# A change to a kernel

A Trainium2 kernel in raw Bass for eight cores. Each change is traced through the code before it is run; then its result is given, and at the end why.

## The inputs

From the reference program:

~~~python
kernel_name = 'mk_recurrent_d1_jaxref_1024_afed31'
def setup_inputs(seed: int = 0):
    np.random.seed(seed)
    _w = jnp.asarray
    def _L0_attn_setup():
        import jax, jax.numpy as jnp
        import numpy as np
        EMBED_DIM = 1024
        VALUE_DIM = 2048
        NUM_HEADS = 8
        KEY_DIM = EMBED_DIM // NUM_HEADS
        HEAD_DIM = VALUE_DIM // NUM_HEADS
        EPS = 1e-05
        B, S = (2, 2048)
        def _xavier(k, shape, gain):
            a = gain * np.sqrt(6.0 / (shape[0] + shape[1]))
            return jax.random.uniform(k, shape, jnp.float32, -a, a)
        def _rel_pos(slen):
            lin = jnp.linspace(0.0, 1.0, KEY_DIM // 2)
            angle = jnp.repeat(1.0 / 10000.0 ** lin, 2)
            decay = jnp.log1p(-2.0 ** (-5.0 - jnp.arange(NUM_HEADS, dtype=jnp.float32)))
            idx = jnp.arange(slen, dtype=jnp.float32)
            sin = jnp.sin(idx[:, None] * angle[None, :])
            cos = jnp.cos(idx[:, None] * angle[None, :])
            diff = idx[:, None] - idx[None, :]
            m = jnp.where(diff[None] >= 0, jnp.exp(diff[None] * decay[:, None, None]), 0.0)
            m = m / jnp.sqrt(m.sum(-1, keepdims=True))
            return (sin, cos, m)
        def _rotate_every_two(x):
            x1 = x[..., ::2]
            x2 = x[..., 1::2]
            return jnp.stack((-x2, x1), axis=-1).reshape(x.shape)
        key = jax.random.key(seed)
        ks = jax.random.split(key, 6)
        g = 2.0 ** (-2.5)
        return {'x': jax.random.normal(ks[0], (B, S, EMBED_DIM), jnp.float32), 'wq': _xavier(ks[1], (EMBED_DIM, EMBED_DIM), g), 'wk': _xavier(ks[2], (EMBED_DIM, EMBED_DIM), g), 'wv': _xavier(ks[3], (EMBED_DIM, VALUE_DIM), g), 'wg': _xavier(ks[4], (EMBED_DIM, VALUE_DIM), g), 'wo': _xavier(ks[5], (VALUE_DIM, EMBED_DIM), 1.0)}
    _L0_attn_in = _L0_attn_setup()
    def _L0_ffn_setup():
        import jax, jax.numpy as jnp
        import numpy as np
        INT8_MAX = 127.0
        def _absmax_scale(x, axes):
            amax = jnp.max(jnp.abs(x), axis=axes, keepdims=True)
            return jnp.maximum(amax, 1e-12) / INT8_MAX
        key = jax.random.key(seed)
        k1, k2 = jax.random.split(key)
        lhs = jax.random.normal(k1, (4, 8192, 1024), dtype=jnp.float32)
        rhs = jax.random.normal(k2, (1024, 1024), dtype=jnp.float32)
        return {'lhs': lhs, 'rhs': rhs}
    _L0_ffn_in = _L0_ffn_setup()
    _d = {
        "L0_attn_x": _L0_attn_in["x"],
        "L0_attn_wq": _L0_attn_in["wq"],
        "L0_attn_wk": _L0_attn_in["wk"],
        "L0_attn_wv": _L0_attn_in["wv"],
        "L0_attn_wg": _L0_attn_in["wg"],
        "L0_attn_wo": _L0_attn_in["wo"],
        "L0_ffn_rhs": _L0_ffn_in["rhs"],
    }
    _x0 = _d["L0_attn_x"]
    _d["L0_attn_x"] = jax.random.normal(jax.random.fold_in(jax.random.key(seed), 1), (8, 2048, 1024), dtype=_x0.dtype)
    del _x0
    return _d
~~~

## The kernel

This version passes the check below. Parts that the changes do not touch are left out, as marked.

~~~python
import numpy as np
import ml_dtypes
import concourse.bass as bass
import concourse.mybir as mybir
from concourse.bass_utils import run_bass_kernel_spmd
F32 = mybir.dt.float32
BF16 = mybir.dt.bfloat16
U8 = mybir.dt.uint8
AF = mybir.ActivationFunctionType
ALU = mybir.AluOpType
AX = mybir.AxisListType
NCORES = 8
S = 2048
D = 1024
H = 8
NT = 16
NC = 8
NU = 32
MAGIC = 12582912.0
EPS = 1e-5
VW = 264
R0 = 5
X0 = R0 + NC
NXF = 6
_TABLES = None
def _host_tables():
# ... lines 27 to 30 left out
    theta = 10000.0 ** (-m_idx / 63.0)
    t_idx = np.arange(S, dtype=np.float64)
    ang = theta[:, None] * t_idx[None, :]
    cos = np.concatenate([np.cos(ang), np.cos(ang)], axis=0)
    sin = np.concatenate([-np.sin(ang), np.sin(ang)], axis=0)
    d_h = 1.0 - 2.0 ** (-5.0 - np.arange(H, dtype=np.float64))
    msum = (1.0 - d_h[:, None] ** (t_idx[None, :] + 1.0)) / (1.0 - d_h[:, None])
    j = np.arange(128, dtype=np.float64)
    i = np.arange(256, dtype=np.float64)
    msk = np.zeros((128, H, 384), dtype=np.float64)
    for h in range(H):
        msk[:, h, 0:256] = np.where(i[None, :] >= j[:, None], d_h[h] ** (-j[:, None]), 0.0)
        msk[:, h, 256:384] = np.where(j[None, :] >= j[:, None], d_h[h] ** (-(128.0 + j[:, None])), 0.0)
    msk *= 128.0 ** -0.5
    btab = (d_h[:, None] ** (1024.0 - t_idx[None, :])) * 128.0 ** -0.5
    arel = d_h[:, None] ** (t_idx[None, :] % 256.0) / np.sqrt(msum)
    wtab = 1.0 / arel ** 2
    def by_tile(a):
        return a.reshape(H, NT, 128).transpose(2, 0, 1).reshape(128, H * NT)
    cols = np.concatenate([by_tile(btab), by_tile(wtab)], axis=1)
    _TABLES = dict(
        cs=np.ascontiguousarray(np.concatenate([cos, sin], axis=1).astype(ml_dtypes.bfloat16)),
        msk=np.ascontiguousarray(msk.reshape(128, H * 384).astype(ml_dtypes.bfloat16)),
        cols=np.ascontiguousarray(cols.astype(np.float32)),
        ident=np.eye(128, dtype=np.float32),
        identb=np.eye(128, dtype=np.float32).astype(ml_dtypes.bfloat16))
    return _TABLES
D_H = [1.0 - 2.0 ** (-5.0 - h) for h in range(H)]
def rhs_block(u):
    return u - R0 if R0 <= u < R0 + NC else None
def x_rows(u):
    return u - X0 if X0 <= u < X0 + NT else None
def transposes_in_order():
    uses = [("x", i) for i in range(4)]
    for u in range(NU):
        if u >= 1:
            uses.append(("k", u - 1))
        if u < 3:
            uses += [("x", 4 * u + 4), ("x", 4 * u + 5), ("x", 4 * u + 6)]
        if u >= 2:
            uses.append(("z", u - 2))
        if u < 3:
            uses.append(("x", 4 * u + 7))
        if rhs_block(u - 1) is not None:
            uses.append(("r", rhs_block(u - 1)))
    uses += [("q", 0), ("k", NU - 1), ("q", 1), ("z", NU - 2), ("q", 2), ("q", 3), ("z", NU - 1)]
    uses += [("q", i) for i in range(4, NT)]
    return uses
T_USES = transposes_in_order()
T_AT = {use: n for n, use in enumerate(T_USES)}
T_DVE = {use: sum(1 for k, _ in T_USES[:n + 1] if k == "k") for n, use in enumerate(T_USES)}
T_ACT = {use: n + 1 - T_DVE[use] for n, use in enumerate(T_USES)}
STAGED = [("x", i) for i in range(NT)] + [("r", n) for n in range(NC)] + [("q", i) for i in range(NT)]
def build_nc():
    nc = bass.Bass("TRN2", target_bir_lowering=False)
    d_x = nc.dram_tensor("x_tm", [S, D], F32, kind="ExternalInput").ap()
    d_wqk = nc.dram_tensor("wqk", [H, 128, 2048], F32, kind="ExternalInput").ap()
    d_wvg = nc.dram_tensor("wvg", [H, 128, 4096], F32, kind="ExternalInput").ap()
    d_wo = nc.dram_tensor("wo", [2 * D, D], F32, kind="ExternalInput").ap()
    d_rhsT = nc.dram_tensor("rhsT", [D, D], F32, kind="ExternalInput").ap()
    d_cs = nc.dram_tensor("cs_in", [128, 2 * S], BF16, kind="ExternalInput").ap()
    d_msk = nc.dram_tensor("msk_in", [128, H * 384], BF16, kind="ExternalInput").ap()
    d_cols = nc.dram_tensor("cols_in", [128, 2 * H * NT], F32, kind="ExternalInput").ap()
    d_id = nc.dram_tensor("ident", [128, 128], F32, kind="ExternalInput").ap()
    d_idb = nc.dram_tensor("identb", [128, 128], BF16, kind="ExternalInput").ap()
    d_out = nc.dram_tensor("out", [S, D], F32, kind="ExternalOutput").ap()
    def sb(name, cols, dtype):
        return nc.alloc_sbuf_tensor(name, [128, cols], dtype).ap()
# ... lines 99 to 103 left out
    sw_r = sb("sw_r", 4096, U8)
    rq = sb("rq", 8 * 1024, BF16)
    rsb = sb("rsb", 1024, F32)
    msk = sb("msk", H * 384, BF16)
    cols = sb("cols", 2 * H * NT, F32)
    t1 = sb("t1", 1024, BF16)
    qkr = sb("qkr", 2048, BF16)
    kts = sb("kts", 1024, BF16)
    vt = sb("vt", 8 * VW, BF16)
    gs = sb("gs", 2048, BF16)
    scb = sb("scb", 768, BF16)
    zs = sb("zs", 2048, BF16)
    stb = sb("stb", 2 * VW, BF16)
    sqj = sb("sqj", 256, BF16)
    xs = sb("xs", 2048, F32)
# ... lines 119 to 152 left out
    hlf = sm[:, 112:128]
# ... lines 154 to 157 left out
    ssq = ep[:, 0:8]
    wcl = ep[:, 8:16]
    ycl = ep[:, 16:24]
    fcl = ep[:, 24:32]
    ps_p = [nc.alloc_psum_tensor(f"psP{k}", [128, 512], F32).ap() for k in range(2)]
    ps_o = [nc.alloc_psum_tensor(f"psO{k}", [128, 512], F32).ap() for k in range(3)]
    ps_c = nc.alloc_psum_tensor("psC", [128, 512], F32).ap()
    ps_s = nc.alloc_psum_tensor("psS", [128, 512], F32).ap()
    ps_t = nc.alloc_psum_tensor("psT", [128, 1024], BF16).ap()
# ... lines 167 to 181 left out
    s_cF = sem("scores_filled")
    s_oF = sem("out_filled")
    s_sF = sem("state_filled")
# ... lines 185 to 189 left out
    s_sq = sem("squares")
    s_st = sem("state_copied")
# ... lines 192 to 198 left out
    s_cM = sem("scores_masked")
    s_w = sem("floor_done")
    s_z = sem("z_tile")
# ... lines 202 to 210 left out
    s_f = sem("rms_factor")
    s_fot = sem("out_tile")
    def sync(s):
# ... lines 214 to 216 left out
        for i in range(4, 8):
            s.dma_start(out=x0[:, i, :], in_=d_x[128 * i:128 * i + 128, :]).then_inc(s_x0[i], 16)
        s.dma_start(out=msk[:, :], in_=d_msk).then_inc(s_msk, 16)
        for i in range(8, NT):
            s.dma_start(out=x0[:, i, :], in_=d_x[128 * i:128 * i + 128, :]).then_inc(s_x0[i], 16)
        for u in range(NU):
# ... lines 223 to 236 left out
            if u == 28:
                s.wait_ge(s_fill, 6 * 28)
                for i in range(3):
                    s.dma_start(out=xf[:, i, :], in_=d_x[128 * i:128 * i + 128, :]).then_inc(s_xf[i], 16)
        s.wait_ge(s_fill, 6 * NU)
        for i in range(3, NXF):
            s.dma_start(out=xf[:, i, :], in_=d_x[128 * i:128 * i + 128, :]).then_inc(s_xf[i], 16)
# ... lines 244 to 255 left out
    def gpsimd(g):
        npl = [0]
        def step(ins):
            npl[0] += 1
            ins.then_inc(s_p, 1)
        def rstd(i):
            g.wait_ge(s_bn, i + 1)
            step(g.tensor_scalar(rsd[:, i:i + 1], mv[:, 2 * i + 1:2 * i + 2], EPS, None, ALU.add))
            g.wait_ge(s_p, npl[0])
            g.tensor_tensor(rsd[:, i:i + 1], rsd[:, i:i + 1], hlf[:, 0:1], ALU.pow).then_inc(s_rs, 1)
        def factor(n):
            c = (2 * n) % 8
            g.wait_ge(s_w, 2 * n + 2)
            step(g.tensor_tensor(ycl[:, c:c + 2], wcl[:, c:c + 2], ssq[:, c:c + 2], ALU.add))
            g.wait_ge(s_p, npl[0])
            g.tensor_tensor(fcl[:, c:c + 2], ycl[:, c:c + 2], hlf[:, 0:2], ALU.pow).then_inc(s_f, 1)
        g.dma_start(out=wqk[0], in_=d_wqk[0].rearrange("p (c f) -> p c f", c=8)).then_inc(s_wqk[0], 16)
        g.dma_start(out=wvg[0], in_=d_wvg[0].rearrange("p (c f) -> p c f", c=8)).then_inc(s_wvg[0], 16)
        g.wait_ge(s_init, 1)
        for i in range(4):
            rstd(i)
        for u in range(NU + 1):
# ... lines 278 to 289 left out
                g.dma_start(out=wo[:, 4 * k:4 * k + 4, :],
                            in_=d_wo[512 * k:512 * k + 512, :].rearrange("(c p) f -> p c f", p=128)
                            ).then_inc(s_wo[k], 16)
            if u >= 1:
                factor(2 * u - 2)
            if u < 3:
                for i in range(4 * u + 4, 4 * u + 8):
                    rstd(i)
            if u >= 1:
                factor(2 * u - 1)
        for i in range(NT):
            for hf in range(2):
                g.wait_ge(s_gt, 2 * i + hf + 1)
                xh = xf[:, i % NXF, 512 * hf:512 * hf + 512]
                g.tensor_add(xh, gt[:, hf, :], xh).then_inc(s_fot, 1)
    def vector(v):
        nv = [0]
        def step(ins):
            nv[0] += 1
            ins.then_inc(s_v, 1)
        def staging_free(kind, i):
            n = STAGED.index((kind, i))
            if n >= 2:
                v.wait_ge(s_tF, T_AT[STAGED[n - 2]] + 1)
            return stg[:, 1024 * (n % 2):1024 * (n % 2) + 1024]
        def stats(i):
            b = bst[:, 12 * (i % 2):12 * (i % 2) + 12]
            v.wait_ge(s_x0[i], 16)
            v.bn_stats(b[:, 0:6], x0[:, i, 0:512])
            step(v.bn_stats(b[:, 6:12], x0[:, i, 512:1024]))
            v.wait_ge(s_v, nv[0])
            v.bn_aggr(mv[:, 2 * i:2 * i + 2], b).then_inc(s_bn, 1)
        def normalise(i):
            dst = staging_free("x", i)
            v.wait_ge(s_rs, i + 1)
            v.tensor_scalar(dst, x0[:, i, :], mv[:, 2 * i:2 * i + 1], rsd[:, i:i + 1],
                            ALU.subtract, ALU.mult).then_inc(s_nrm, 1)
        def x_group(tg):
            for i in range(4 * tg, 4 * tg + 4):
                stats(i)
                if i > 4 * tg:
                    normalise(i - 1)
            normalise(4 * tg + 3)
        def mask(n):
            h = n // 8
            v.wait_ge(s_cF, n + 1)
            v.tensor_tensor(scb[:, 384 * (n % 2):384 * (n % 2) + 384], ps_c[:, 0:384],
                            msk[:, 384 * h:384 * h + 384], ALU.mult).then_inc(s_cM, 1)
        def keys(a):
            p = a % 2
            v.wait_ge(s_tF, T_AT[("k", a)] + 1)
            v.tensor_tensor(kts[:, 512 * p:512 * p + 512].rearrange("p (i f) -> p i f", i=4),
                            ps_t[:, 0:512].rearrange("p (i f) -> p i f", i=4),
                            btab[:, 4 * a:4 * a + 4].unsqueeze(2).to_broadcast([128, 4, 128]),
                            ALU.mult).then_inc(s_tD, 1)
        def floor(t):
            v.wait_ge(s_sq, t + 1)
            sc = ps_o[t % 3][:, 256:257]
            v.scalar_tensor_tensor(wcl[:, t % 8:t % 8 + 1], sc, sc, wtab[:, t:t + 1],
                                   ALU.mult, ALU.max).then_inc(s_w, 1)
        def ztile(t):
            a, i = t // 4, t % 4
            p = a % 2
            v.wait_ge(s_f, t // 2 + 1)
            if i == 0 and a >= 2:
                v.wait_ge(s_tF, T_AT[("z", a - 2)] + 1)
            v.scalar_tensor_tensor(zs[:, 1024 * p + 256 * i:1024 * p + 256 * i + 256],
                                   ps_o[t % 3][:, 0:256], fcl[:, t % 8:t % 8 + 1],
                                   gs[:, 1024 * p + 256 * i:1024 * p + 256 * i + 256],
                                   ALU.mult, ALU.mult).then_inc(s_z, 1)
        def cs_of(u, k):
            o = S * k + 512 * (u % 4)
            return cs[:, o:o + 512].unsqueeze(1).to_broadcast([128, 2, 512])
        def rope_cos(u):
            v.wait_ge(s_drn, 6 * u + 2)
            step(v.tensor_tensor(t1.rearrange("p (b t) -> p b t", b=2),
                                 qk[:, u % 2, :].rearrange("p (b t) -> p b t", b=2),
                                 cs_of(u, 0), ALU.mult))
        def rope_sin(u):
            p = u % 2
            v.wait_ge(s_swp[p], 32 * (u // 2 + 1))
            swt = sw[:, p, :].rearrange("p (b t) -> p b t", b=2)
            step(v.tensor_tensor(swt, swt, cs_of(u, 1), ALU.mult))
            v.wait_ge(s_v, nv[0])
            v.tensor_tensor(qkr[:, 1024 * p:1024 * p + 1024], t1, sw[:, p, :],
                            ALU.add).then_inc(s_rope, 1)
        def side(u):
            n = u - R0
            if not 0 <= n < NC + NT:
                return
            xt = xs[:, 1024 * (n % 2):1024 * (n % 2) + 1024]
            v.wait_ge(s_sin[n % 2], 16 * (n // 2 + 1))
            if n >= NC:
                i = n - NC
                v.reduce_max(xmx[:, i:i + 1], xt, axis=AX.X)
                v.tensor_reduce(xmn[:, i:i + 1], xt, axis=AX.X, op=ALU.min).then_inc(s_side, 1)
                return
            step(v.reduce_max(ram, xt, axis=AX.X, apply_absolute_value=True))
            v.wait_ge(s_v, nv[0])
            step(v.tensor_scalar(rsc[:, n:n + 1], ram, 1e-12, 1.0 / 127.0, ALU.max, ALU.mult))
            v.wait_ge(s_v, nv[0])
            step(v.reciprocal(ric[:, n:n + 1], rsc[:, n:n + 1]))
            v.wait_ge(s_v, nv[0])
            step(v.tensor_scalar(xt, xt, ric[:, n:n + 1], None, ALU.mult))
            dst = staging_free("r", n)
            v.wait_ge(s_v, nv[0])
            step(v.tensor_scalar(dst, xt, MAGIC, MAGIC, ALU.add, ALU.subtract))
            v.wait_ge(s_v, nv[0])
            v.tensor_copy(ram, rsc[:, n:n + 1]).then_inc(s_side, 1)
        def diagonals(g):
            if g:
                v.wait_ge(s_bF, g)
            v.wait_ge(s_v, nv[0])
            for k in range(4):
                ins = v.tensor_scalar(dia[:, 128 * k:128 * k + 128], idf,
                                      rsc[:, 4 * g + k:4 * g + k + 1], None, ALU.mult)
            ins.then_inc(s_dia, 1)
        def row_scales():
            def c3(a):
                return a.rearrange("p (i s) -> p i s", s=1)
            v.wait_ge(s_side, NC + NT)
            v.tensor_tensor(c3(tm), c3(xmx), mean, ALU.subtract)
            step(v.tensor_tensor(c3(xmn), mean, c3(xmn), ALU.subtract))
# ... lines 413 to 423 left out
            step(v.tensor_tensor(c3(ms), c3(s3), mean, ALU.mult))
        def quantise(i):
            v.wait_ge(s_xf[i % NXF], 16 * (i // NXF + 1))
            v.wait_ge(s_v, nv[0])
            if i:
                v.wait_ge(s_qn, i)
            step(v.tensor_scalar(xs[:, 0:1024], xf[:, i % NXF, :], s3[:, i:i + 1], ms[:, i:i + 1],
                                 ALU.mult, ALU.subtract))
            dst = staging_free("q", i)
            v.wait_ge(s_v, nv[0])
            v.tensor_scalar(dst, xs[:, 0:1024], MAGIC, MAGIC, ALU.add, ALU.subtract).then_inc(s_qn, 1)
        def ffn_drain(i):
            for hf in range(2):
                v.wait_ge(s_fF, 2 * i + hf + 1)
                if i:
                    v.wait_ge(s_g2, 2 * (i - 1) + hf + 1)
                v.tensor_tensor(fin[:, hf, :], ps_p[hf][:, 0:512], rsb[:, 512 * hf:512 * hf + 512],
                                ALU.mult).then_inc(s_fD, 1)
        v.memset(hlf, -0.5)
        v.memset(ones, 1.0)
        v.memset(vt, 0.0).then_inc(s_init, 1)
        for i in range(8):
            if i == 0:
                v.wait_ge(s_init, 1)
            ins = v.memset(vt[:, VW * i + 256:VW * i + 257], 1.0)
        ins.then_inc(s_init, 1)
        x_group(0)
        v.wait_ge(s_col, 32)
        for u in range(NU + 1):
            a = u - 1
            if u == 1:
                v.wait_ge(s_msk, 16)
            if a >= 0:
                mask(2 * a)
                keys(a)
                if u == NU:
                    quantise(2)
                floor(4 * a)
                floor(4 * a + 1)
            if u == 0:
                v.wait_ge(s_cs, 16)
            if u < NU:
                rope_cos(u)
            if u == NU:
                v.wait_ge(s_bD, 2)
                ffn_drain(0)
            if a >= 0:
                mask(2 * a + 1)
                ztile(4 * a)
                ztile(4 * a + 1)
            if u < 3:
                x_group(u + 1)
            if u < NU:
                rope_sin(u)
            if u == NU:
                ffn_drain(1)
            if a >= 0:
                floor(4 * a + 2)
                floor(4 * a + 3)
            side(u)
            if u == R0 + NC:
                diagonals(0)
            if u == R0 + NC + 1:
                diagonals(1)
            if u == X0 + NT:
                row_scales()
            if u == NU - 2:
                quantise(0)
            if u == NU - 1:
                quantise(1)
            if u == NU:
                quantise(3)
            if a >= 0:
                ztile(4 * a + 2)
                ztile(4 * a + 3)
        ffn_drain(2)
        for i in range(NT):
            for hf in range(2):
# ... lines 502 to 506 left out
                v.tensor_tensor(gt[:, hf, :], ps_o[n % 3][:, 0:512],
                                g2[:, i % 4, 512 * hf:512 * hf + 512], ALU.mult).then_inc(s_gt, 1)
            if i + 3 < NT:
                ffn_drain(i + 3)
            if i + 4 < NT:
                quantise(i + 4)
    def scalar(s):
# ... lines 514 to 516 left out
        def empty_psT(use, dst, src):
            s.wait_ge(s_tF, T_AT[use] + 1)
            s.copy(dst, src).then_inc(s_tA, 1)
        def blocks(n):
            return ps_t[:, 0:1024].rearrange("p (c t) -> p c t", c=n)
        def x_tile(i):
            empty_psT(("x", i), xnT[:, i // 4, :, 128 * (i % 4):128 * (i % 4) + 128], blocks(8))
        def z_unit(a):
            h, tg = a // 4, a % 4
            s.wait_ge(s_tF, T_AT[("z", a)] + 1)
            s.activation(zT[:, 2 * h:2 * h + 2, 512 * tg:512 * tg + 512], blocks(2), AF.Copy,
                         scale=EPS ** -0.5).then_inc(s_tA, 1)
        def q_tile(i):
            if i >= 2:
                s.wait_ge(s_fF, 2 * (i - 2) + 2)
            empty_psT(("q", i), qt[:, 1024 * (i % 2):1024 * (i % 2) + 1024], ps_t[:, 0:1024])
        def half(u, b):
            s.wait_ge(s_fill, 6 * u + b + 1)
            if b == 0 and u >= 2:
                s.wait_ge(s_rope, u - 1)
            s.copy(qk[:, u % 2, 512 * b:512 * b + 512], ps_p[b][:, 0:512]).then_inc(s_drn, 1)
        def value_gate(u, k):
            p = u % 2
            b = ps_p[k % 2]
            s.wait_ge(s_fill, 6 * u + 2 + k + 1)
            if u >= 2:
                s.wait_ge(s_z, 4 * (u - 2) + k + 1)
            s.copy(vt[:, VW * (4 * p + k):VW * (4 * p + k) + 256], b[:, 0:256])
            s.activation(gs[:, 1024 * p + 256 * k:1024 * p + 256 * k + 256], b[:, 256:512], AF.Silu
                         ).then_inc(s_drn, 1)
        def squares(t):
            s.wait_ge(s_oF, t + 1)
            if t:
                s.wait_ge(s_sq, t)
            s.activation(sqj, ps_o[t % 3][:, 0:256], AF.Square, scale=1.0 / (16.0 * EPS ** 0.5),
                         accum_out=ssq[:, t % 8:t % 8 + 1]).then_inc(s_sq, 1)
        def state(n):
            h, c = n // 8, n % 8
            if c == 7:
                return
            m = 7 * h + c
            s.wait_ge(s_sF, m + 1)
            s.activation(stb[:, VW * (m % 2):VW * (m % 2) + 257], ps_s[:, 0:257], AF.Copy,
                         scale=float(D_H[h] ** (256.0 * (c + 1) - 1024.0))).then_inc(s_st, 1)
        def silu(i):
            for hf in range(2):
                s.wait_ge(s_fD, 2 * i + hf + 1)
                if i >= 4:
                    s.wait_ge(s_gt, 2 * (i - 4) + hf + 1)
                s.activation(g2[:, i % 4, 512 * hf:512 * hf + 512], fin[:, hf, :], AF.Silu,
                             scale=ls[:, i:i + 1]).then_inc(s_g2, 1)
        for i in range(4):
            x_tile(i)
        s.wait_ge(s_init, 2)
        for u in range(NU):
            a = u - 1
            half(u, 0)
            half(u, 1)
            if a >= 0:
                squares(4 * a)
                squares(4 * a + 1)
                state(2 * a)
            value_gate(u, 0)
            if R0 + NC + 1 <= u < R0 + NC + 3:
                g = u - (R0 + NC + 1)
                s.wait_ge(s_bF, g + 1)
                s.copy(rsb[:, 512 * g:512 * g + 512], ps_c[:, 0:512]).then_inc(s_bD, 1)
            if u < 3:
                x_tile(4 * u + 4)
            value_gate(u, 1)
            if u < 3:
                x_tile(4 * u + 5)
            if a >= 0:
                squares(4 * a + 2)
                squares(4 * a + 3)
                state(2 * a + 1)
            value_gate(u, 2)
            if u < 3:
                x_tile(4 * u + 6)
            if u >= 2:
                z_unit(u - 2)
            value_gate(u, 3)
            if u < 3:
                x_tile(4 * u + 7)
            n = rhs_block(u - 1)
            if n is not None:
                empty_psT(("r", n), rq.rearrange("p (c f) -> p c f", c=8)[:, :, 128 * n:128 * n + 128],
                          blocks(8))
        a = NU - 1
        q_tile(0)
        q_tile(1)
        squares(4 * a)
        squares(4 * a + 1)
        state(2 * a)
        z_unit(NU - 2)
        silu(0)
        q_tile(2)
        squares(4 * a + 2)
        squares(4 * a + 3)
        silu(1)
        q_tile(3)
        silu(2)
        z_unit(NU - 1)
        silu(3)
        for i in range(4, NT):
            q_tile(i)
            silu(i)
    def tensor(t):
        nT = [0]
        def claim_psT(use):
            n = nT[0]
            assert T_USES[n] == use, (n, use, T_USES[n])
            if n:
                last = T_USES[n - 1]
                if last[0] == "k":
                    t.wait_ge(s_tD, T_DVE[last])
                else:
                    t.wait_ge(s_tA, T_ACT[last])
            nT[0] += 1
        def transpose_blocks(use, srcs):
            claim_psT(use)
            for j, src in enumerate(srcs):
                ins = t.transpose(ps_t[:, 128 * j:128 * j + 128], src, idb)
            ins.then_inc(s_tF, 1)
        def staged(kind, i):
            n = STAGED.index((kind, i))
            b = stg[:, 1024 * (n % 2):1024 * (n % 2) + 1024]
            transpose_blocks((kind, i), [b[:, 128 * c:128 * c + 128] for c in range(NC)])
        def x_tile(i):
            t.wait_ge(s_nrm, i + 1)
            staged("x", i)
        def z_unit(a):
            p = a % 2
            t.wait_ge(s_z, 4 * a + 4)
            transpose_blocks(("z", a), [zs[:, 1024 * p + 256 * i + 128 * c:1024 * p + 256 * i + 128 * c + 128]
                                        for c in range(2) for i in range(4)])
        def fill(u, k):
            h, tg = u // 4, u % 4
            n = 6 * u + k
            b = ps_p[k % 2]
            if n >= 2:
                t.wait_ge(s_drn, n - 1)
            if tg == 0 and k == 0:
                t.wait_ge(s_wqk[h % 2], 16 * (h // 2 + 1))
            if tg == 0 and k == 2:
                t.wait_ge(s_wvg[h % 2], 16 * (h // 2 + 1))
            if h == 0 and k == 0:
                t.wait_ge(s_tA, T_ACT[("x", 4 * tg + 3)])
            for c in range(NC):
                if k < 2:
                    ins = t.matmul(b[:, 0:512], wqk[h % 2][:, c, 128 * k:128 * k + 128],
                                   xnT[:, tg, c, :], start=(c == 0), stop=(c == NC - 1))
                else:
                    ins = t.matmul(b[:, 0:512], xnT[:, tg, c, 128 * (k - 2):128 * (k - 2) + 128],
                                   wvg[h % 2][:, c, :], start=(c == 0), stop=(c == NC - 1))
            ins.then_inc(s_fill, 1)
        def scores(a, c):
            n = 2 * a + c
            q = qkr[:, 1024 * (a % 2):1024 * (a % 2) + 512]
            k = qkr[:, 1024 * (a % 2) + 512:1024 * (a % 2) + 1024]
            if n:
                t.wait_ge(s_cM, n)
            if c == 0:
                t.wait_ge(s_rope, a + 1)
            t.matmul(ps_c[:, 0:256], k[:, 256 * c:256 * c + 128], q[:, 256 * c:256 * c + 256],
                     start=True, stop=True)
            t.matmul(ps_c[:, 256:384], k[:, 256 * c + 128:256 * c + 256],
                     q[:, 256 * c + 128:256 * c + 256], start=True, stop=True).then_inc(s_cF, 1)
        def keys(a):
            o = 1024 * (a % 2) + 512
            transpose_blocks(("k", a), [qkr[:, o + 128 * i:o + 128 * i + 128] for i in range(4)])
        def outputs(a, c):
            h, tg = a // 4, a % 4
            n = 2 * a + c
            cc = 2 * tg + c
            p = a % 2
            sc = scb[:, 384 * (n % 2):384 * (n % 2) + 384]
            if c == 0:
                t.wait_ge(s_drn, 6 * a + 6)
            if cc:
                t.wait_ge(s_st, 7 * h + cc)
            for i in range(2):
                m = 4 * a + 2 * c + i
                o = ps_o[m % 3][:, 0:257]
                if m >= 3:
                    t.wait_ge(s_z, m - 2)
                if cc:
                    sl = VW * ((7 * h + cc - 1) % 2)
                    t.matmul(o, qkr[:, 1024 * p + 256 * c + 128 * i:1024 * p + 256 * c + 128 * i + 128],
                             stb[:, sl:sl + 257], start=True, stop=False)
                if i == 0:
                    t.wait_ge(s_cM, n + 1)
                for j in range(i + 1):
                    vo = VW * (4 * p + 2 * c + j)
                    so = 128 * i if j == 0 else 256
                    ins = t.matmul(o, sc[:, so:so + 128], vt[:, vo:vo + 257],
                                   start=(cc == 0 and j == 0), stop=(j == i))
                ins.then_inc(s_oF, 1)
        def state(a, c):
            h, tg = a // 4, a % 4
            cc = 2 * tg + c
            p = a % 2
            if cc == 7:
                return
            if 7 * h + cc:
                t.wait_ge(s_st, 7 * h + cc)
            if c == 0:
                t.wait_ge(s_tD, T_DVE[("k", a)])
            for j in range(2):
                ko = 512 * p + 128 * (2 * c + j)
                vo = VW * (4 * p + 2 * c + j)
                ins = t.matmul(ps_s[:, 0:257], kts[:, ko:ko + 128], vt[:, vo:vo + 257],
                               start=(cc == 0 and j == 0), stop=(cc == 6 and j == 1),
                               skip_group_check=True)
            ins.then_inc(s_sF, 1)
        def scale_rows(g):
            t.wait_ge(s_dia, g + 1)
            t.wait_ge(s_cM, 2 * (R0 + NC + 1 + g) - 1)
            for k in range(4):
                ins = t.matmul(ps_c[:, 128 * k:128 * k + 128], ones, dia[:, 128 * k:128 * k + 128],
                               start=True, stop=True)
            ins.then_inc(s_bF, 1)
        def ffn(i, hf):
            if hf == 0:
                t.wait_ge(s_tA, T_ACT[("q", i)])
            if i:
                t.wait_ge(s_fD, 2 * (i - 1) + hf + 1)
            for c in range(NC):
                ins = t.matmul(ps_p[hf][:, 0:512], qt[:, 1024 * (i % 2) + 128 * c:1024 * (i % 2) + 128 * c + 128],
                               rq[:, 1024 * c + 512 * hf:1024 * c + 512 * hf + 512],
                               start=(c == 0), stop=(c == NC - 1))
            ins.then_inc(s_fF, 1)
        def q_tile(i):
            t.wait_ge(s_qn, i + 1)
            staged("q", i)
# ... lines 752 to 754 left out
        for u in range(NU):
            a = u - 1
            fill(u, 0)
            if a >= 0:
                scores(a, 0)
                keys(a)
            fill(u, 1)
            if a >= 0:
                outputs(a, 0)
                state(a, 0)
            fill(u, 2)
            if R0 + NC + 1 <= u < R0 + NC + 3:
                scale_rows(u - (R0 + NC + 1))
                t.wait_ge(s_bD, u - (R0 + NC + 1) + 1)
            if a >= 0:
                scores(a, 1)
            if u < 3:
                x_tile(4 * u + 4)
            fill(u, 3)
            if u < 3:
                x_tile(4 * u + 5)
            if a >= 0:
                outputs(a, 1)
                state(a, 1)
            fill(u, 4)
            if u < 3:
                x_tile(4 * u + 6)
            if u >= 2:
                z_unit(u - 2)
            fill(u, 5)
            if u < 3:
                x_tile(4 * u + 7)
            n = rhs_block(u - 1)
            if n is not None:
                t.wait_ge(s_side, n + 1)
                staged("r", n)
        a = NU - 1
        q_tile(0)
        scores(a, 0)
        keys(a)
        t.wait_ge(s_drn, 6 * NU)
        ffn(0, 0)
        q_tile(1)
        ffn(0, 1)
        outputs(a, 0)
        state(a, 0)
        z_unit(NU - 2)
        ffn(1, 0)
        scores(a, 1)
        q_tile(2)
        ffn(1, 1)
        outputs(a, 1)
        ffn(2, 0)
        q_tile(3)
        ffn(2, 1)
        for i in range(NT):
            if i == 12:
                t.wait_ge(s_tA, T_ACT[("z", NU - 1)])
            for hf in range(2):
                n = 2 * i + hf
                if n >= 3:
                    t.wait_ge(s_gt, n - 2)
                elif n < 2:
                    t.wait_ge(s_z, 4 * NU - 1 + n)
                if n == 1:
                    z_unit(NU - 1)
                elif hf == 1 and i + 3 < NT:
                    q_tile(i + 3)
                for c in range(16):
                    if n == 0 and c % 4 == 0:
                        t.wait_ge(s_wo[c // 4], 16)
                    ins = t.matmul(ps_o[n % 3][:, 0:512], zT[:, c, 128 * i:128 * i + 128],
                                   wo[:, c, 512 * hf:512 * hf + 512],
                                   start=(c == 0), stop=(c == 15))
                ins.then_inc(s_wF, 1)
            if i + 3 < NT:
                ffn(i + 3, 0)
# ... lines 832 to 839 left out
_NC_CACHE = None
def kernel(L0_attn_x, L0_attn_wq, L0_attn_wk, L0_attn_wv, L0_attn_wg,
# ... lines 842 to 844 left out
    if _NC_CACHE is None:
        _NC_CACHE = build_nc()
# ... lines 847 to 850 left out
    def halves(w):
        w = np.asarray(w, dtype=np.float32).reshape(NC, 128, H, 64, 2)
        return w.transpose(2, 1, 0, 4, 3).reshape(H, 128, NC, 128)
    def wide(w):
        return np.asarray(w, dtype=np.float32).reshape(NC, 128, H, 256).transpose(2, 1, 0, 3)
# ... lines 856 to 861 left out
        in_maps.append(dict(x_tm=np.ascontiguousarray(x[c]), wqk=wqk, wvg=wvg, wo=wo, rhsT=rhsT,
                            cs_in=tabs["cs"], msk_in=tabs["msk"], cols_in=tabs["cols"],
                            ident=tabs["ident"], identb=tabs["identb"]))
# ... lines 865 to 867 left out
~~~

## The check

Each version is built for the chip and then run in the instruction-level simulator with its race detector on. The run must end, and the outputs must be finite and agree with the reference within bounds. A version can fail by a data race, a semaphore race, a deadlock, NaN or inf, wrong values, a read of memory that it has not written, or a refusal by the build. The simulator fills memory that was never written with NaN and refuses most reads of bytes that still belong to an earlier tile. The race detector takes semaphore waits and drains, with what follows from them, as order. Queue order serves between TensorE's matmuls and transposes, except in the row-tile case below; on another engine it does not order a compute instruction's write after an earlier compute instruction's read, whatever the distance. It also counts as data races, when nothing orders them, two engines on one PSUM bank and 32-partition quadrant, reads included; two matmuls from different row tiles of one tiling mode into one bank and quadrant; and two Pool instructions in which different Q7 cores both read or both write the same 16 partitions, the cores being counted from each operand's start partition. A wait on an engine's compute instruction covers its earlier compute instructions. Most reads of SBUF or PSUM bytes last written under another tensor's name are refused, padding included.

## Change 1, to the kernel above

~~~diff
--- before.py
+++ after.py
@@ -36,21 +36,19 @@
     d_h = 1.0 - 2.0 ** (-5.0 - np.arange(H, dtype=np.float64))
     msum = (1.0 - d_h[:, None] ** (t_idx[None, :] + 1.0)) / (1.0 - d_h[:, None])
     j = np.arange(128, dtype=np.float64)
-    i = np.arange(256, dtype=np.float64)
-    msk = np.zeros((128, H, 384), dtype=np.float64)
+    msk = np.zeros((128, H, 128), dtype=np.float64)
     for h in range(H):
-        msk[:, h, 0:256] = np.where(i[None, :] >= j[:, None], d_h[h] ** (-j[:, None]), 0.0)
-        msk[:, h, 256:384] = np.where(j[None, :] >= j[:, None], d_h[h] ** (-(128.0 + j[:, None])), 0.0)
+        msk[:, h, :] = np.where(j[None, :] >= j[:, None], d_h[h] ** (-j[:, None]), 0.0)
     msk *= 128.0 ** -0.5
     btab = (d_h[:, None] ** (1024.0 - t_idx[None, :])) * 128.0 ** -0.5
-    arel = d_h[:, None] ** (t_idx[None, :] % 256.0) / np.sqrt(msum)
+    arel = d_h[:, None] ** (t_idx[None, :] % 128.0) / np.sqrt(msum)
     wtab = 1.0 / arel ** 2
     def by_tile(a):
         return a.reshape(H, NT, 128).transpose(2, 0, 1).reshape(128, H * NT)
     cols = np.concatenate([by_tile(btab), by_tile(wtab)], axis=1)
     _TABLES = dict(
         cs=np.ascontiguousarray(np.concatenate([cos, sin], axis=1).astype(ml_dtypes.bfloat16)),
-        msk=np.ascontiguousarray(msk.reshape(128, H * 384).astype(ml_dtypes.bfloat16)),
+        msk=np.ascontiguousarray(msk.reshape(128, H * 128).astype(ml_dtypes.bfloat16)),
         cols=np.ascontiguousarray(cols.astype(np.float32)),
         ident=np.eye(128, dtype=np.float32),
         identb=np.eye(128, dtype=np.float32).astype(ml_dtypes.bfloat16))
@@ -89,7 +87,7 @@
     d_wo = nc.dram_tensor("wo", [2 * D, D], F32, kind="ExternalInput").ap()
     d_rhsT = nc.dram_tensor("rhsT", [D, D], F32, kind="ExternalInput").ap()
     d_cs = nc.dram_tensor("cs_in", [128, 2 * S], BF16, kind="ExternalInput").ap()
-    d_msk = nc.dram_tensor("msk_in", [128, H * 384], BF16, kind="ExternalInput").ap()
+    d_msk = nc.dram_tensor("msk_in", [128, H * 128], BF16, kind="ExternalInput").ap()
     d_cols = nc.dram_tensor("cols_in", [128, 2 * H * NT], F32, kind="ExternalInput").ap()
     d_id = nc.dram_tensor("ident", [128, 128], F32, kind="ExternalInput").ap()
     d_idb = nc.dram_tensor("identb", [128, 128], BF16, kind="ExternalInput").ap()
@@ -104,14 +102,14 @@
     sw_r = sb("sw_r", 4096, U8)
     rq = sb("rq", 8 * 1024, BF16)
     rsb = sb("rsb", 1024, F32)
-    msk = sb("msk", H * 384, BF16)
+    msk = sb("msk", H * 128, BF16)
     cols = sb("cols", 2 * H * NT, F32)
     t1 = sb("t1", 1024, BF16)
     qkr = sb("qkr", 2048, BF16)
     kts = sb("kts", 1024, BF16)
     vt = sb("vt", 8 * VW, BF16)
     gs = sb("gs", 2048, BF16)
-    scb = sb("scb", 768, BF16)
+    scb = sb("scb", 256, BF16)
     zs = sb("zs", 2048, BF16)
     stb = sb("stb", 2 * VW, BF16)
     sqj = sb("sqj", 256, BF16)
@@ -263,12 +261,12 @@
             step(g.tensor_scalar(rsd[:, i:i + 1], mv[:, 2 * i + 1:2 * i + 2], EPS, None, ALU.add))
             g.wait_ge(s_p, npl[0])
             g.tensor_tensor(rsd[:, i:i + 1], rsd[:, i:i + 1], hlf[:, 0:1], ALU.pow).then_inc(s_rs, 1)
-        def factor(n):
-            c = (2 * n) % 8
-            g.wait_ge(s_w, 2 * n + 2)
-            step(g.tensor_tensor(ycl[:, c:c + 2], wcl[:, c:c + 2], ssq[:, c:c + 2], ALU.add))
+        def factor(t):
+            c = t % 8
+            g.wait_ge(s_w, t + 1)
+            step(g.tensor_tensor(ycl[:, c:c + 1], wcl[:, c:c + 1], ssq[:, c:c + 1], ALU.add))
             g.wait_ge(s_p, npl[0])
-            g.tensor_tensor(fcl[:, c:c + 2], ycl[:, c:c + 2], hlf[:, 0:2], ALU.pow).then_inc(s_f, 1)
+            g.tensor_tensor(fcl[:, c:c + 1], ycl[:, c:c + 1], hlf[:, 0:1], ALU.pow).then_inc(s_f, 1)
         g.dma_start(out=wqk[0], in_=d_wqk[0].rearrange("p (c f) -> p c f", c=8)).then_inc(s_wqk[0], 16)
         g.dma_start(out=wvg[0], in_=d_wvg[0].rearrange("p (c f) -> p c f", c=8)).then_inc(s_wvg[0], 16)
         g.wait_ge(s_init, 1)
@@ -290,13 +288,17 @@
                 g.dma_start(out=wo[:, 4 * k:4 * k + 4, :],
                             in_=d_wo[512 * k:512 * k + 512, :].rearrange("(c p) f -> p c f", p=128)
                             ).then_inc(s_wo[k], 16)
+            if u >= 2:
+                factor(4 * u - 5)
             if u >= 1:
-                factor(2 * u - 2)
+                factor(4 * u - 4)
+                factor(4 * u - 3)
             if u < 3:
                 for i in range(4 * u + 4, 4 * u + 8):
                     rstd(i)
             if u >= 1:
-                factor(2 * u - 1)
+                factor(4 * u - 2)
+        factor(4 * NU - 1)
         for i in range(NT):
             for hf in range(2):
                 g.wait_ge(s_gt, 2 * i + hf + 1)
@@ -330,11 +332,11 @@
                 if i > 4 * tg:
                     normalise(i - 1)
             normalise(4 * tg + 3)
-        def mask(n):
-            h = n // 8
-            v.wait_ge(s_cF, n + 1)
-            v.tensor_tensor(scb[:, 384 * (n % 2):384 * (n % 2) + 384], ps_c[:, 0:384],
-                            msk[:, 384 * h:384 * h + 384], ALU.mult).then_inc(s_cM, 1)
+        def mask(t):
+            h = t // 16
+            v.wait_ge(s_cF, t + 1)
+            v.tensor_tensor(scb[:, 128 * (t % 2):128 * (t % 2) + 128], ps_c[:, 0:128],
+                            msk[:, 128 * h:128 * h + 128], ALU.mult).then_inc(s_cM, 1)
         def keys(a):
             p = a % 2
             v.wait_ge(s_tF, T_AT[("k", a)] + 1)
@@ -350,7 +352,7 @@
         def ztile(t):
             a, i = t // 4, t % 4
             p = a % 2
-            v.wait_ge(s_f, t // 2 + 1)
+            v.wait_ge(s_f, t + 1)
             if i == 0 and a >= 2:
                 v.wait_ge(s_tF, T_AT[("z", a - 2)] + 1)
             v.scalar_tensor_tensor(zs[:, 1024 * p + 256 * i:1024 * p + 256 * i + 256],
@@ -454,22 +456,29 @@
             if u == 1:
                 v.wait_ge(s_msk, 16)
             if a >= 0:
-                mask(2 * a)
+                mask(4 * a)
                 keys(a)
-                if u == NU:
-                    quantise(2)
-                floor(4 * a)
-                floor(4 * a + 1)
+            if a >= 1:
+                floor(4 * a - 1)
+                ztile(4 * a - 1)
+            if u == NU:
+                quantise(2)
+            if a >= 0:
+                mask(4 * a + 1)
             if u == 0:
                 v.wait_ge(s_cs, 16)
             if u < NU:
                 rope_cos(u)
+            if a >= 0:
+                floor(4 * a)
             if u == NU:
                 v.wait_ge(s_bD, 2)
                 ffn_drain(0)
             if a >= 0:
-                mask(2 * a + 1)
+                mask(4 * a + 2)
                 ztile(4 * a)
+                floor(4 * a + 1)
+                mask(4 * a + 3)
                 ztile(4 * a + 1)
             if u < 3:
                 x_group(u + 1)
@@ -479,7 +488,6 @@
                 ffn_drain(1)
             if a >= 0:
                 floor(4 * a + 2)
-                floor(4 * a + 3)
             side(u)
             if u == R0 + NC:
                 diagonals(0)
@@ -495,7 +503,8 @@
                 quantise(3)
             if a >= 0:
                 ztile(4 * a + 2)
-                ztile(4 * a + 3)
+        floor(4 * NU - 1)
+        ztile(4 * NU - 1)
         ffn_drain(2)
         for i in range(NT):
             for hf in range(2):
@@ -550,14 +559,14 @@
                 s.wait_ge(s_sq, t)
             s.activation(sqj, ps_o[t % 3][:, 0:256], AF.Square, scale=1.0 / (16.0 * EPS ** 0.5),
                          accum_out=ssq[:, t % 8:t % 8 + 1]).then_inc(s_sq, 1)
-        def state(n):
-            h, c = n // 8, n % 8
-            if c == 7:
+        def state(t):
+            h, i = t // 16, t % 16
+            if i == 15:
                 return
-            m = 7 * h + c
+            m = 15 * h + i
             s.wait_ge(s_sF, m + 1)
             s.activation(stb[:, VW * (m % 2):VW * (m % 2) + 257], ps_s[:, 0:257], AF.Copy,
-                         scale=float(D_H[h] ** (256.0 * (c + 1) - 1024.0))).then_inc(s_st, 1)
+                         scale=float(D_H[h] ** (128.0 * (i + 1) - 1024.0))).then_inc(s_st, 1)
         def silu(i):
             for hf in range(2):
                 s.wait_ge(s_fD, 2 * i + hf + 1)
@@ -573,10 +582,12 @@
             half(u, 0)
             half(u, 1)
             if a >= 0:
+                state(4 * a)
                 squares(4 * a)
+            value_gate(u, 0)
+            if a >= 0:
+                state(4 * a + 1)
                 squares(4 * a + 1)
-                state(2 * a)
-            value_gate(u, 0)
             if R0 + NC + 1 <= u < R0 + NC + 3:
                 g = u - (R0 + NC + 1)
                 s.wait_ge(s_bF, g + 1)
@@ -584,13 +595,15 @@
             if u < 3:
                 x_tile(4 * u + 4)
             value_gate(u, 1)
+            if a >= 0:
+                state(4 * a + 2)
+                squares(4 * a + 2)
             if u < 3:
                 x_tile(4 * u + 5)
-            if a >= 0:
-                squares(4 * a + 2)
+            value_gate(u, 2)
+            if a >= 0:
+                state(4 * a + 3)
                 squares(4 * a + 3)
-                state(2 * a + 1)
-            value_gate(u, 2)
             if u < 3:
                 x_tile(4 * u + 6)
             if u >= 2:
@@ -605,13 +618,15 @@
         a = NU - 1
         q_tile(0)
         q_tile(1)
+        state(4 * a)
         squares(4 * a)
+        state(4 * a + 1)
         squares(4 * a + 1)
-        state(2 * a)
         z_unit(NU - 2)
         silu(0)
+        state(4 * a + 2)
+        squares(4 * a + 2)
         q_tile(2)
-        squares(4 * a + 2)
         squares(4 * a + 3)
         silu(1)
         q_tile(3)
@@ -670,68 +685,61 @@
                     ins = t.matmul(b[:, 0:512], xnT[:, tg, c, 128 * (k - 2):128 * (k - 2) + 128],
                                    wvg[h % 2][:, c, :], start=(c == 0), stop=(c == NC - 1))
             ins.then_inc(s_fill, 1)
-        def scores(a, c):
-            n = 2 * a + c
-            q = qkr[:, 1024 * (a % 2):1024 * (a % 2) + 512]
-            k = qkr[:, 1024 * (a % 2) + 512:1024 * (a % 2) + 1024]
+        def scores(a, i):
+            o = 1024 * (a % 2) + 128 * i
+            n = 4 * a + i
             if n:
                 t.wait_ge(s_cM, n)
-            if c == 0:
+            if i == 0:
                 t.wait_ge(s_rope, a + 1)
-            t.matmul(ps_c[:, 0:256], k[:, 256 * c:256 * c + 128], q[:, 256 * c:256 * c + 256],
-                     start=True, stop=True)
-            t.matmul(ps_c[:, 256:384], k[:, 256 * c + 128:256 * c + 256],
-                     q[:, 256 * c + 128:256 * c + 256], start=True, stop=True).then_inc(s_cF, 1)
+            t.matmul(ps_c[:, 0:128], qkr[:, o + 512:o + 640], qkr[:, o:o + 128],
+                     start=True, stop=True).then_inc(s_cF, 1)
         def keys(a):
             o = 1024 * (a % 2) + 512
             transpose_blocks(("k", a), [qkr[:, o + 128 * i:o + 128 * i + 128] for i in range(4)])
-        def outputs(a, c):
-            h, tg = a // 4, a % 4
-            n = 2 * a + c
-            cc = 2 * tg + c
+        def outputs(a, i):
+            h = a // 4
+            n = 4 * a + i
             p = a % 2
-            sc = scb[:, 384 * (n % 2):384 * (n % 2) + 384]
-            if c == 0:
+            ti = n % 16
+            o = ps_o[n % 3][:, 0:257]
+            if i == 0:
                 t.wait_ge(s_drn, 6 * a + 6)
-            if cc:
-                t.wait_ge(s_st, 7 * h + cc)
-            for i in range(2):
-                m = 4 * a + 2 * c + i
-                o = ps_o[m % 3][:, 0:257]
-                if m >= 3:
-                    t.wait_ge(s_z, m - 2)
-                if cc:
-                    sl = VW * ((7 * h + cc - 1) % 2)
-                    t.matmul(o, qkr[:, 1024 * p + 256 * c + 128 * i:1024 * p + 256 * c + 128 * i + 128],
-                             stb[:, sl:sl + 257], start=True, stop=False)
-                if i == 0:
-                    t.wait_ge(s_cM, n + 1)
-                for j in range(i + 1):
-                    vo = VW * (4 * p + 2 * c + j)
-                    so = 128 * i if j == 0 else 256
-                    ins = t.matmul(o, sc[:, so:so + 128], vt[:, vo:vo + 257],
-                                   start=(cc == 0 and j == 0), stop=(j == i))
-                ins.then_inc(s_oF, 1)
-        def state(a, c):
-            h, tg = a // 4, a % 4
-            cc = 2 * tg + c
+            if n >= 3:
+                t.wait_ge(s_z, n - 2)
+            if ti:
+                t.wait_ge(s_st, 15 * h + ti)
+                sl = VW * ((15 * h + ti - 1) % 2)
+                t.matmul(o, qkr[:, 1024 * p + 128 * i:1024 * p + 128 * i + 128], stb[:, sl:sl + 257],
+                         start=True, stop=False)
+            t.wait_ge(s_cM, n + 1)
+            vo = VW * (4 * p + i)
+            t.matmul(o, scb[:, 128 * (n % 2):128 * (n % 2) + 128], vt[:, vo:vo + 257],
+                     start=(ti == 0), stop=True).then_inc(s_oF, 1)
+        def state(a, i):
+            h = a // 4
+            n = 4 * a + i
             p = a % 2
-            if cc == 7:
+            ti = n % 16
+            if ti == 15:
                 return
-            if 7 * h + cc:
-                t.wait_ge(s_st, 7 * h + cc)
-            if c == 0:
+            if 15 * h + ti:
+                t.wait_ge(s_st, 15 * h + ti)
+            if i == 0:
                 t.wait_ge(s_tD, T_DVE[("k", a)])
-            for j in range(2):
-                ko = 512 * p + 128 * (2 * c + j)
-                vo = VW * (4 * p + 2 * c + j)
-                ins = t.matmul(ps_s[:, 0:257], kts[:, ko:ko + 128], vt[:, vo:vo + 257],
-                               start=(cc == 0 and j == 0), stop=(cc == 6 and j == 1),
-                               skip_group_check=True)
-            ins.then_inc(s_sF, 1)
+            ko = 512 * p + 128 * i
+            vo = VW * (4 * p + i)
+            t.matmul(ps_s[:, 0:257], kts[:, ko:ko + 128], vt[:, vo:vo + 257],
+                     start=(ti == 0), stop=(ti == 14), skip_group_check=True).then_inc(s_sF, 1)
+        def tile_step(a, i):
+            if a >= 0:
+                outputs(a, i)
+                state(a, i)
+                if i < 3:
+                    scores(a, i + 1)
         def scale_rows(g):
             t.wait_ge(s_dia, g + 1)
-            t.wait_ge(s_cM, 2 * (R0 + NC + 1 + g) - 1)
+            t.wait_ge(s_cM, 4 * (R0 + NC + g) + 2)
             for k in range(4):
                 ins = t.matmul(ps_c[:, 128 * k:128 * k + 128], ones, dia[:, 128 * k:128 * k + 128],
                                start=True, stop=True)
@@ -759,24 +767,24 @@
                 scores(a, 0)
                 keys(a)
             fill(u, 1)
-            if a >= 0:
-                outputs(a, 0)
-                state(a, 0)
+            tile_step(a, 0)
             fill(u, 2)
+            if a >= 0:
+                outputs(a, 1)
+                state(a, 1)
             if R0 + NC + 1 <= u < R0 + NC + 3:
                 scale_rows(u - (R0 + NC + 1))
                 t.wait_ge(s_bD, u - (R0 + NC + 1) + 1)
             if a >= 0:
-                scores(a, 1)
+                scores(a, 2)
             if u < 3:
                 x_tile(4 * u + 4)
             fill(u, 3)
+            tile_step(a, 2)
             if u < 3:
                 x_tile(4 * u + 5)
-            if a >= 0:
-                outputs(a, 1)
-                state(a, 1)
             fill(u, 4)
+            tile_step(a, 3)
             if u < 3:
                 x_tile(4 * u + 6)
             if u >= 2:
@@ -795,15 +803,15 @@
         t.wait_ge(s_drn, 6 * NU)
         ffn(0, 0)
         q_tile(1)
+        tile_step(a, 0)
         ffn(0, 1)
-        outputs(a, 0)
-        state(a, 0)
+        tile_step(a, 1)
         z_unit(NU - 2)
         ffn(1, 0)
-        scores(a, 1)
+        tile_step(a, 2)
         q_tile(2)
         ffn(1, 1)
-        outputs(a, 1)
+        tile_step(a, 3)
         ffn(2, 0)
         q_tile(3)
         ffn(2, 1)
~~~

### Trace

1. The diff, hunk by hunk.
 - `_host_tables`: `msk` goes from [128, H, 384] to [128, H, 128]; the `arel` exponent becomes `t_idx % 128`.
 - `d_msk`, `msk` and `scb` shrink to H*128 and 256 columns.
 - gpsimd: `factor` handles one tile (s_w, s_p, s_f; `ycl`, `wcl`, `ssq`, `fcl` slot t % 8). Calls become 4u-5, 4u-4, 4u-3, then rstd, then 4u-2, with a final 127.
 - vector: `mask(t)` per 128-row tile, ps_c 0:128, `scb` slot t % 2; `ztile` waits s_f t+1; the loop is reordered, and tile 4a+3 moves into the next trip.
 - scalar: `state(t)` per tile, m = 15h+i, `stb` slot m % 2; state and squares are interleaved with value_gate.
 - tensor: `scores`, `outputs` and `state` per tile; new `tile_step`; the scale_rows wait changes; loop and tail are reordered.

2. Table algebra. A within-tile score scales by d^(i-j): `arel` gives d^(t % 128) and the mask gives d^(-j), for i >= j. The state holds d^(1024-s) weights. The copy scale D_H^(128(i+1)-1024) turns these into d^(128(i+1)-s), and tile i+1 multiplies by d^(t-128(i+1)). The product is d^(t-s). `wtab` uses the same `arel`. The algebra closes.

3. `scb` slots: can mask(2) overwrite slot 0 while outputs(0,0) reads it? mask(2) waits `s_cF` 3, raised by scores(0,2). TensorE issues that after outputs(0,0) and outputs(0,1), and a wait on it covers both. In a middle trip, a = 10, mask(40) waits scores(10,0), which comes after `tile_step(9, 3)`. Ordered.

4. `stb` and ps_s. Tile ti reads slot (15h+ti-1) % 2 after `t.wait_ge(s_st, 15 * h + ti)`. For h = 0, ti = 1, that is slot 0 after copy 0. For h = 1, ti = 0, the TensorE state matmul waits s_st 15, so copies 0..14 are done before `start=True` overwrites ps_s. Copy m waits `s_sF` m+1. Its matmul follows the outputs of the same tile, and the last reader of copy m-2 is earlier still on TensorE. The last tile, t = 127, has i = 15 and returns on both sides, so the absent scalar call matches.

5. ps_o and the small rings. outputs(n) waits `s_z` n-2, so ztile(n-3) has finished, and that ztile waited on factor, which waited on floor, which waited on squares. The bank has no other live user. `factor(t)` writes `fcl` slot t % 8 after `s_w` t+1. floor(t) follows ztile(t-8) on VectorE, so the old reader is covered. `ssq` slot t % 8 is rewritten by squares(t), whose s_oF leads back to ztile(t-3), past factor(t-8). Pool order is 4a-1, 4a, 4a+1, 4a+2, the same as the floors. Some Pool lines before these calls are left out, and nothing is assumed of them.

6. `vt` and `gs`. value_gate(u, k) writes `vt` slot 4p+k after `s_fill` 6u+3+k. On TensorE that fill follows state(u-2, k), so the reader is covered. `gs` is guarded by `s_z` 4(u-2)+k+1. At k = 3 this needs ztile(4(u-2)+3) = ztile(4a-1), which VectorE now runs near the top of trip u. No loop appears there.

7. ps_c with scale_rows. At u = 14, a = 13, the wait is 4*13+2 = 54, that is mask(53) done, the tile just issued. scores(13,2) follows the `s_bD` wait. ScalarE reaches the `rsb` copy after state(53) and squares(53), both fed before scale_rows on TensorE. This closes.

8. In-order queues at u = 0. With a = -1 there are no masks. VectorE runs rope_cos(0), x_group(1) and rope_sin(0); TensorE runs the fills and x_tile(4..7). After x_group(0) and x_group(1), `s_nrm` stands at 8. Trip 0 finishes.

9. In-order queues at u = 1, a = 0. TensorE order, from the new lines: fill(1,0), scores(0,0), keys(0), fill(1,1), `tile_step(a, 0)` (outputs 0, state 0, scores(0,1)), fill(1,2), outputs(0,1), state(0,1), scores(0,2), then `x_tile(4 * u + 4)` = x_tile(8), then fill(1,3), then `tile_step(a, 2)`. Only the last issues scores(0,3).
 VectorE order: mask(0), keys(0), mask(1), rope_cos(1), floor(0), mask(2), ztile(0), floor(1), mask(3), ztile(1), then `x_group(u + 1)` = x_group(2).

10. Does x_tile(8) meet its normalised input in time? It runs `t.wait_ge(s_nrm, i + 1)` with i = 8, so it needs `s_nrm` 9. The ninth increment comes from normalise(8), inside x_group(2). On VectorE that stands behind `mask(4 * a + 3)` = mask(3), which runs `v.wait_ge(s_cF, t + 1)` with t = 3, so it needs `s_cF` 4.

11. Who supplies `s_cF` 4? Its only incrementer is the matmul in `scores`. Counts 1 to 3 come from scores(0,0), (0,1) and (0,2). The fourth is scores(0,3), issued by `if i < 3: scores(a, i + 1)` in `tile_step(a, 2)`, behind x_tile(8) on TensorE's queue.
 Could TensorE pass over the blocked x_tile(8)? The Trainium skill (TensorE: Matmul & The Clock Gate) allows only weight loads to be pulled ahead; matmuls start and complete in program order. The explicit semaphore wait also stands in TensorE's own stream before scores(0,3). VectorE is described there as a strict FIFO, so x_group(2) cannot pass mask(3).

12. Cross-check with the old order. Before the change, VectorE's second mask, mask(1), needed scores(0,1), which TensorE issued before x_tile(8), and x_group(2) came after it. The change puts a mask before x_group whose scores lie after x_tile(8). The cycle is new: x_tile(8) → normalise(8) → mask(3) → scores(0,3) → x_tile(8).

13. Is everything up to the block reachable? mask(2) needs scores(0,2), which waits `s_cM` 2 from mask(1). ztile(0) waits `s_f` 1, from Pool's factor(0) after floor(0). floor(1) waits `s_sq` 2, from ScalarE's squares(1) after value_gate(1,0), fed by fill(1,2) and outputs(0,1). All precede x_tile(8) on TensorE. VectorE therefore arrives at mask(3) and TensorE at x_tile(8), on any schedule. Should a left-out wait hold some engine earlier, the cycle would still not be undone, since neither increment has another source.

14. Remaining places. The same pattern stands at u = 2 (x_tile(12), mask(7), x_group(3)). From u = 3 the x tiles are gone. In the tail, scores(31,3) comes in `tile_step(a, 2)`, before q_tile(2), while VectorE's quantise(2) comes before mask(125); quantise(3) follows mask(127). No cycle shows there.

15. Weighing. The buffer, bank and numeric steps close, and no race was found in the part that runs before the block. The one fault is certain on every schedule: TensorE waits for `s_nrm` 9 at x_tile(8), VectorE waits for `s_cF` 4 at mask(3), and each holds what the other needs. The forecast is a deadlock in trip u = 1.

Verdict before the run: it deadlocks (chance of passing: 2 in 100).

### Result

The version deadlocked.

~~~text
DeadlockException: Deadlock detected!
simulate(): machine quiescent with 5 timeline(s) still parked — deadlock:
  Core 0: DVE waits for PE, PE waits for DVE.
  Core 0: DVE is stuck at I-1104 (EventSemaphore, just before kernel.py:338): scores_filled (Sem142) is 3 and must be >= 4. PE I-4464 (Matmult, kernel.py:695) would add 1, but comes 26 instructions after I-4438, where PE is stuck; 124 more instructions would add to it.
  Core 0: PE is stuck at I-4438 (EventSemaphore, just before kernel.py:654): normalised (Sem157) is 8 and must be >= 9. DVE I-1120 (TensorScalarPtr, kernel.py:327) would add 1, but comes 16 instructions after I-1104, where DVE is stuck; 7 more instructions would add to it.
  Core 0: PL is stuck at I-377 (EventSemaphore, just before kernel.py:261): stats_done (Sem156) is 8 and must be >= 9. DVE I-1112 (BNStatsAggregate, kernel.py:323) would add 1, but comes 8 instructions after I-1104, where DVE is stuck; 7 more instructions would add to it.
  Core 0: SP is stuck at I-70 (EventSemaphore, just before kernel.py:225): proj_drained (Sem148) is 9 and must be >= 14. ACT I-2768 (Activation, kernel.py:554) would add 1, but comes 4 instructions after I-2764, where ACT is stuck; 182 more instructions would add to it.
  Core 0: ACT is stuck at I-2764 (EventSemaphore, just before kernel.py:528): psT_filled (Sem141) is 9 and must be >= 10. PE I-4447 (Matmult, kernel.py:654) would add 1, but comes 9 instructions after I-4438, where PE is stuck; 94 more instructions would add to it.
~~~

## Trying a fix

Steps 10 and 11 found this cycle: DVE at `mask(3)` holds scores_filled at 3 of 4, while PE at `x_tile(8)` holds normalised at 8 of 9. The x transpose must follow `tile_step(a, 2)`; that placement also mends the repeats at u = 2.

~~~diff
--- before.py
+++ after.py
@@ -778,9 +778,8 @@
             if a >= 0:
                 scores(a, 2)
-            if u < 3:
-                x_tile(4 * u + 4)
             fill(u, 3)
             tile_step(a, 2)
             if u < 3:
+                x_tile(4 * u + 4)
                 x_tile(4 * u + 5)
             fill(u, 4)
~~~

`scores(a, 3)` now precedes both x transposes. Its waits need only `mask(4 * a + 2)` and state copy 4a+1, which lie before the x work on their engines. `T_USES` keeps its order, and `fill(u, 3)` needs only the drain by `half(u, 1)`. ScalarE waits longer at its x copy, but nothing before the moved transpose needs later ScalarE work. The remaining risk is a left-out wait on Pool or a fault beyond trip 1 that the deadlock hid. Chance of passing: 88 in 100.

The patched version passed the check.

The run confirms that the moved call removes the deadlock, here in the simulator and not on a chip. The patch cures the fault. It gives up `fill(u, 3)` and `tile_step(a, 2)` between the two x transposes. "Its waits need only" is false of the steps up to `scores(a, 3)`: at `a >= 1`, `outputs(a, 2)` also waits `s_z` 4a, from `ztile(4a-1)`. "Must follow" is too strong: the cycle could also be cut on VectorE, by placing `mask(4 * a + 3)` behind `x_group(u + 1)`, which was not run. "ScalarE waits longer" was not timed.

## Why change 1 failed

The deciding rule is that an in-order queue holds its later instructions behind a wait. The Trainium skill's TensorE page calls VectorE strict FIFO and keeps matmuls in program order. Before the change, both `scores` calls of a trip stood ahead of `x_tile(4 * u + 4)`, and both masks ahead of `x_group(u + 1)`. By the skill's hang page, which names unsatisfiable waits as a cause, a chip would hang too.

The trace in hindsight. The forecast of a deadlock was right, and steps 10 and 11 decided it. The failing run also shows that both engines do reach the block, the doubt step 13 left over unseen waits. Step 5 noted left-out Pool lines without leaning on them. The second place in step 14, at `u = 2`, was never reached in the failing run; the patched version does not have it, since the same move serves every trip below 3. That version ran to the end, which bears out step 14's reading of the tail.

To carry over. When a change splits one step into more semaphore handshakes between two in-order engines, list both queues for each kind of trip, the first ones and the tail included, and check that no consumer's wait stands ahead of work that the producer needs before it can issue that handshake.
